# A change to a kernel

A Trainium2 kernel in raw Bass. Each change is traced through the code before it is run; then its result is given, and at the end why.

## The inputs

The reference program's inputs, by name, type and shape:

~~~text
x: float32 [16, 112, 256]
ctx_512: float32 [16, 375, 128]
L0_xattn_Wq: float32 [256, 256]
L0_xattn_bq: float32 [256]
L0_xattn_Wk: float32 [128, 256]
L0_xattn_bk: float32 [256]
L0_xattn_Wv: float32 [128, 256]
L0_xattn_bv: float32 [256]
L0_ffn_weight: float8_e4m3fn [256, 256]
L0_ffn_weight_scale: float32 []
L0_ffn_bias: float32 [256]
~~~

## The kernel

This version passes the check below.

~~~python
import concourse.bass as bass
from concourse import mybir
from contextlib import ExitStack
B, Q, DX = 16, 112, 256
K, DC = 375, 128
KP, KJ = 125, 3
PAIRS = B // 2
XC = DX // 128
FP8_MAX = 448.0
EPS = 1e-5
AMAX_FLOOR = 1e-12
CENTRE = -float(DX)
PAST = 2
XB_AT = ((), (0,), (1, 2), (3,), (4, 5), (6,), (7,)) + ((),) * 6
GROUPS = (range(0, 1), range(1, 2), range(2, 3), range(3, 4), range(4, 6), range(6, PAIRS))
def pairs_in(g):
    return slice(GROUPS[g].start, GROUPS[g].stop)
X_WHOLE = range(2, PAIRS - 1)
def x_landed(g):
    return 16 * sum(2 if n in X_WHOLE else 1 for n in GROUPS[g])
def groups_with(p):
    return sum(1 for pairs in GROUPS if pairs.start <= p.n)
class Pair:
    def __init__(self, half, k):
        self.half, self.k = half, k
    def back(self, pairs):
        return Pair(self.half, self.k - pairs)
    @property
    def n(self):
        return 2 * self.half + self.k
    @property
    def side(self):
        return self.k % 2
    @property
    def turn(self):
        return self.half + self.k // 2
    def exists(self):
        return not isinstance(self.half, int) or 0 <= self.n < PAIRS
def count(p, per=1, h=None, before=0):
    return 2 * per * p.half + (per * (p.k + PAST) + (per if h is None else h + 1) - before)
def xattn_ffn_kernel(nc, x, ctx, ctx_t, wq_t, wk_t, wv, bq, bv, w_t, w_scale, bias, out):
    fp32, bf16 = mybir.dt.float32, mybir.dt.bfloat16
    u8, u16, u32 = mybir.dt.uint8, mybir.dt.uint16, mybir.dt.uint32
    ALU, ACT, AX = mybir.AluOpType, mybir.ActivationFunctionType, mybir.AxisListType
    stack = ExitStack()
    with stack:
        def sb(name, shape, dt=fp32):
            return stack.enter_context(nc.sbuf_tensor(name, shape, dt))
        def ps(name, shape, dt=fp32):
            return stack.enter_context(nc.psum_tensor(name, shape, dt))
        def sem(name):
            return stack.enter_context(nc.semaphore(name))
        ident = sb("ident", [128, 128])
        ident_b = sb("ident_b", [128, 128], bf16)
        warm = sb("warm", [128, 512], bf16)
        wq_ts = sb("wq_ts", [128, XC, DX])
        wk_ts = sb("wk_ts", [128, XC, DC])
        bq_s = sb("bq_s", [128, XC])
        wqk = sb("wqk", [128, XC, DC])
        bqk = sb("bqk", [128, 1])
        wv_s = sb("wv_s", [128, DX])
        bv_b = sb("bv_b", [Q, DX])
        bias_b = sb("bias_b", [Q, DX])
        ws_s = sb("ws_s", [Q, 1])
        ws_neg = sb("ws_neg", [Q, 1])
        eps_s = sb("eps_s", [Q, 1])
        w8 = sb("w8", [128, XC, DX], u8)
        w_bits = sb("w_bits", [128, XC, DX], u16)
        w_mag = sb("w_mag", [128, XC, DX], u16)
        w_sign = sb("w_sign", [128, XC, DX], u16)
        w_sub = sb("w_sub", [128, XC, DX], bf16)
        w_abs = sb("w_abs", [128, XC, DX], bf16)
        w_b = sb("w_b", [128, XC, DX], bf16)
        x_s = sb("x_s", [128, PAIRS, 2, DX])
        ctx_s = sb("ctx_s", [128, PAIRS, 2, KJ, DC])
        ctx_ts = sb("ctx_ts", [DC, PAIRS, 2, K])
        stats_1 = sb("stats_1", [Q, PAIRS, 2, 6])
        moments_1 = sb("moments_1", [Q, PAIRS, 2, 2])
        log_var_1 = sb("log_var_1", [Q, PAIRS, 2])
        rstd_1 = sb("rstd_1", [Q, PAIRS, 2])
        neg_mean_1 = sb("neg_mean_1", [Q, PAIRS, 2])
        def two(name, shape, dt=fp32):
            return [sb(f"{name}_{i}", shape, dt) for i in range(2)]
        xn = two("xn", [Q, 2, DX])
        xn_t = two("xn_t", [128, XC, 2 * Q])
        tq_t = two("tq_t", [DC, 2, Q])
        xb = sb("xb", [Q, PAIRS, 2, DX])
        x1 = two("x1", [Q, 2, DX])
        x1b = two("x1b", [Q, 2, DX])
        sum_2 = two("sum_2", [Q, 2])
        xc = two("xc", [Q, 2, DX])
        square_sum = two("square_sum", [Q, 2])
        log_var_2 = two("log_var_2", [Q, 2])
        rstd_2 = two("rstd_2", [Q, 2])
        abs_max = two("abs_max", [Q, 2])
        q_step = two("q_step", [Q, 2])
        q_scale = two("q_scale", [Q, 2])
        out_scale = two("out_scale", [Q, 2])
        magnitude = two("magnitude", [Q, 2, DX], bf16)
        magic = two("magic", [Q, 2, DX], bf16)
        shifted = two("shifted", [Q, 2, DX])
        quant = two("quant", [Q, 2, DX], bf16)
        quant_t = two("quant_t", [128, XC, 2, Q], bf16)
        out_s = two("out_s", [Q, 2, DX])
        neg_max = sb("neg_max", [Q, 4])
        row_sum = sb("row_sum", [Q, 4])
        row_inv = sb("row_inv", [Q, 4])
        probs = two("probs", [Q, K])
        probs_t = two("probs_t", [KP, KJ, Q])
        pc_t = two("pc_t", [DC, Q])
        squares = sb("squares", [Q, DX])
        ps_x = ps("ps_x", [128, 512])
        ps_s = [ps(f"ps_s{i}", [128, 512]) for i in range(2)]
        ps_p = ps("ps_p", [128, 512])
        ps_o = [ps(f"ps_o{i}", [128, 512]) for i in range(2)]
        ps_q = ps("ps_q", [128, 1024], bf16)
        ps_f = ps("ps_f", [128, 512])
        wqk_in, bq_in, wv_in, w8_in = sem("wqk_in"), sem("bq_in"), sem("wv_in"), sem("w8_in")
        bv_in, bias_in, ws_in = sem("bv_in"), sem("bias_in"), sem("ws_in")
        x_in = [sem(f"x_in{i}") for i in range(len(GROUPS))]
        stats_ready, moments_ready = sem("stats_ready"), sem("moments_ready")
        neg_mean_1_ready = sem("neg_mean_1_ready")
        log_var_1_ready, rstd_1_ready = sem("log_var_1_ready"), sem("rstd_1_ready")
        ctx_in = [sem(f"ctx_in{i}") for i in range(PAIRS)]
        ctx_t_in = [sem(f"ctx_t_in{i}") for i in range(PAIRS)]
        stored = [sem(f"stored{i}") for i in range(2)]
        ident_set, ident_ready, wqk_made, wqk_ready = sem("ident_set"), sem("ident_ready"), sem("wqk_made"), sem("wqk_ready")
        eps_ready, ws_ready, w_step = sem("eps_ready"), sem("ws_ready"), sem("w_step")
        warm_set, second_quant_ready, first_xn_ready = sem("warm_set"), sem("second_quant_ready"), sem("first_xn_ready")
        counted = {"dve": [], "act": [], "pool": [], "pe": []}
        def counting(engine, name, per=1):
            counted[engine].append((sem(name), per))
            return counted[engine][-1][0]
        def start_counts(engine, name):
            for s, per in counted[name]:
                engine.sem_inc(s, PAST * per)
        pc_ready = counting("dve", "pc_ready", 2)
        max_ready = counting("dve", "max_ready", 2)
        inv_ready = counting("dve", "inv_ready")
        x1_ready = counting("dve", "x1_ready", 2)
        abs_max_ready = counting("dve", "abs_max_ready")
        q_step_ready = counting("dve", "q_step_ready")
        q_scale_ready = counting("dve", "q_scale_ready")
        out_scale_ready = counting("dve", "out_scale_ready")
        magic_ready = counting("dve", "magic_ready")
        shifted_ready = counting("dve", "shifted_ready", 2)
        out_ready = counting("dve", "out_ready", 2)
        xt_ready = counting("act", "xt_ready")
        tq_ready = counting("act", "tq_ready")
        probs_ready = counting("act", "probs_ready", 2)
        probs_t_ready = counting("act", "probs_t_ready", 2)
        square_sum_ready = counting("act", "square_sum_ready", 2)
        log_var_2_ready = counting("act", "log_var_2_ready")
        rstd_2_ready = counting("act", "rstd_2_ready")
        magnitude_ready = counting("act", "magnitude_ready", 2)
        quant_t_ready = counting("act", "quant_t_ready")
        xn_ready = counting("pool", "xn_ready")
        xb_ready = counting("pool", "xb_ready")
        xc_ready = counting("pool", "xc_ready", 2)
        x1b_ready = counting("pool", "x1b_ready")
        quant_ready = counting("pool", "quant_ready")
        xt_made = counting("pe", "xt_made")
        tq_made = counting("pe", "tq_made")
        scores_made = counting("pe", "scores_made", 2)
        probs_t_made = counting("pe", "probs_t_made", 2)
        pc_made = counting("pe", "pc_made", 2)
        attn_made = counting("pe", "attn_made", 2)
        quant_t_made = counting("pe", "quant_t_made")
        linear_made = counting("pe", "linear_made")
        ctx_rows = ctx.rearrange("(n h) (p j) d -> n p h j d", h=2, j=KJ)
        ctx_flat = ctx.rearrange("b k d -> (b k) d")
        ctx_cols = ctx_t.rearrange("(n h) d k -> n d h k", h=2)
        x_flat = x.rearrange("b q d -> (b q) d")
        x_all = x.rearrange("(n h) q d -> q n h d", h=2)
        out_rows = out.rearrange("(n h) q d -> n q h d", h=2)
        KP0 = 112
        LAST_LAG = 5
        def pipeline(engine, steps):
            for u in range(PAIRS + LAST_LAG):
                steps(Pair(0, u))
        def in_step(u, n):
            return isinstance(u.half, int) and u.n == n
        def is_last(p):
            return isinstance(p.half, int) and p.n == PAIRS - 1
        def run(stage, p, *h):
            if p.exists():
                stage(p, *h)
        block = stack.enter_context(nc.Block())
        @block.sync
        def _(sp):
            def load_x(g):
                for n in GROUPS[g]:
                    if n not in X_WHOLE:
                        sp.dma_start(x_s[0:Q, n], x_all[:, n]).then_inc(x_in[g], 16)
                    else:
                        for h in range(2):
                            first = (2 * n + h) * Q
                            sp.dma_start(x_s[:, n, h], x_flat[first:first + 128]).then_inc(x_in[g], 16)
            def load_ctx_t(n):
                sp.dma_start(ctx_ts[:, n], ctx_cols[n]).then_inc(ctx_t_in[n], 16)
            def load_ctx(n):
                if n < PAIRS - 1:
                    for h in range(2):
                        first = (2 * n + h) * K
                        sp.dma_start(ctx_s[:, n, h], ctx_flat[first:first + 128 * KJ].rearrange("(p j) d -> p j d", j=KJ))\
                            .then_inc(ctx_in[n], 16)
                    return
                sp.dma_start(ctx_s[0:KP0, n], ctx_rows[n, 0:KP0]).then_inc(ctx_in[n], 16)
                sp.dma_start(ctx_s[KP0:KP, n], ctx_rows[n, KP0:KP]).then_inc(ctx_in[n], 16)
            def store(p):
                sp.wait_ge(out_ready, count(p, 2))
                sp.dma_start(out_rows[p.n], out_s[p.side][:]).then_inc(stored[p.side], 16)
            load_x(0)
            sp.dma_start(wk_ts[:], wk_t.rearrange("(c p) n -> p c n", p=128)).then_inc(wqk_in, 16)
            sp.dma_start(wq_ts[:], wq_t.rearrange("(c p) n -> p c n", p=128)).then_inc(wqk_in, 16)
            sp.dma_start(bq_s[:], bq).then_inc(bq_in, 16)
            load_x(1)
            load_ctx_t(0)
            load_x(2)
            sp.dma_start(bv_b[:], bv.rearrange("(a n) -> a n", a=1).broadcast_to([Q, DX])).then_inc(bv_in, 16)
            load_ctx(0)
            load_x(3)
            sp.dma_start(wv_s[:], wv).then_inc(wv_in, 16)
            sp.dma_start(w8[:], w_t.rearrange("(c p) n -> p c n", p=128)).then_inc(w8_in, 16)
            load_ctx_t(1)
            load_ctx(1)
            load_x(4)
            load_ctx_t(2)
            load_ctx(2)
            load_x(5)
            sp.dma_start(bias_b[:], bias.rearrange("(a n) -> a n", a=1).broadcast_to([Q, DX])).then_inc(bias_in, 16)
            sp.dma_start(ws_s[:], w_scale.broadcast_to([Q, 1])).then_inc(ws_in, 16)
            for n in range(3, PAIRS):
                load_ctx_t(n)
                load_ctx(n)
            for n in range(PAIRS):
                store(Pair(0, n))
            for i in range(2):
                sp.wait_ge(stored[i], 16 * (1 + PAIRS // 2))
        @block.gpsimd
        def _(pool):
            def normalise_1(p):
                pool.wait_ge(neg_mean_1_ready, groups_with(p))
                pool.wait_ge(rstd_1_ready, groups_with(p))
                pool.wait_ge(xt_made, count(p.back(2)))
                for h in range(1 if p.n == 0 else 2):
                    last = pool.tensor_scalar(xn[p.side][:, h], x_s[0:Q, p.n, h], neg_mean_1[:, p.n, h:h + 1],
                                              rstd_1[:, p.n, h:h + 1], ALU.add, ALU.mult)
                last.then_inc(xn_ready, 1)
            def add_bv(p):
                pool.wait_ge(bv_in, 16)
                pool.wait_ge(x_in[groups_with(p) - 1], x_landed(groups_with(p) - 1))
                pool.tensor_tensor(xb[:, p.n], x_s[0:Q, p.n], bv_b[:].unsqueeze(1).broadcast_to([Q, 2, DX]),
                                   ALU.add).then_inc(xb_ready, 1)
            def centre_2(p, h):
                pool.wait_ge(x1_ready, count(p, 2, h))
                pool.wait_ge(square_sum_ready, count(p.back(2), 2))
                pool.wait_ge(shifted_ready, count(p.back(2), 2))
                pool.tensor_scalar(xc[p.side][:, h], x1[p.side][:, h], CENTRE, sum_2[p.side][:, h:h + 1],
                                   ALU.mult, ALU.add).then_inc(xc_ready, 1)
            def add_bias(p):
                pool.wait_ge(bias_in, 16)
                pool.wait_ge(x1_ready, count(p, 2))
                pool.wait_ge(out_ready, count(p.back(2), 2))
                pool.tensor_tensor(x1b[p.side][:], x1[p.side][:], bias_b[:].unsqueeze(1).broadcast_to([Q, 2, DX]),
                                   ALU.add).then_inc(x1b_ready, 1)
            def unshift(p):
                batches = 1 if is_last(p) else 2
                pool.wait_ge(shifted_ready, count(p, 2, batches - 1))
                pool.wait_ge(quant_t_made, count(p.back(2)))
                pool.tensor_tensor(quant[p.side][:, 0:batches], shifted[p.side][:, 0:batches],
                                   magic[p.side][:, 0:batches], ALU.subtract).then_inc(quant_ready, 1)
            def steps(u):
                run(centre_2, u.back(4), 0)
                run(centre_2, u.back(4), 1)
                run(unshift, u.back(5))
                run(add_bias, u.back(5))
                run(normalise_1, u)
                for n in XB_AT[u.n]:
                    add_bv(Pair(0, n))
            start_counts(pool, "pool")
            for m in (ident, ident_b):
                pool.memset(m[:], 0.0).then_inc(ident_set, 1)
            for n, m in enumerate((ident, ident_b)):
                pool.wait_ge(ident_set, n + 1)
                pool.affine_select(out=m[:], in_=m[:], compare_op=ALU.not_equal, fill=1.0, base=0,
                                   pattern=[[-1, 128]], channel_multiplier=1).then_inc(ident_ready, 1)
            pipeline(pool, steps)
        @block.scalar
        def _(act):
            def take_rstd_1(g):
                act.wait_ge(moments_ready, g + 1)
                act.activation(log_var_1[:, pairs_in(g)], moments_1[:, pairs_in(g), :, 1], ACT.Ln,
                               bias=eps_s[:, 0:1]).then_inc(log_var_1_ready, 1)
                act.wait_ge(log_var_1_ready, g + 1)
                act.activation(rstd_1[:, pairs_in(g)], log_var_1[:, pairs_in(g)], ACT.Exp,
                               scale=-0.5).then_inc(rstd_1_ready, 1)
            def evict_wqk():
                act.wait_ge(wqk_made, 1)
                act.activation(wqk[:], ps_s[0][:, 0:XC * DC], ACT.Copy).then_inc(wqk_ready, 1)
            def evict_bqk():
                act.wait_ge(wqk_made, 2)
                act.activation(bqk[:], ps_s[1][:, 0:1], ACT.Copy).then_inc(wqk_ready, 1)
            def evict_xt(p):
                act.wait_ge(xt_made, count(p))
                act.wait_ge(tq_made, count(p.back(2)))
                act.activation(xn_t[p.side][:], ps_x[:, 0:XC * 2 * Q], ACT.Copy).then_inc(xt_ready, 1)
            def evict_tq(p):
                act.wait_ge(tq_made, count(p))
                act.wait_ge(wqk_ready, 2)
                act.wait_ge(scores_made, count(p.back(2), 2))
                act.activation(tq_t[p.side][:], ps_x[:, 0:2 * Q], ACT.Identity, bias=bqk[:, 0:1]).then_inc(tq_ready, 1)
            def exp(p, h):
                slot = 2 * p.side + h
                act.wait_ge(max_ready, count(p, 2, h))
                act.wait_ge(probs_t_made, count(p.back(1), 2, h))
                act.activation(probs[h][:], ps_s[h][0:Q, 0:K], ACT.Exp, bias=neg_max[:, slot:slot + 1],
                               accum_out=row_sum[:, slot:slot + 1]).then_inc(probs_ready, 1)
            def evict_probs_t(p, h):
                act.wait_ge(probs_t_made, count(p, 2, h))
                act.wait_ge(pc_made, count(p.back(1), 2, h))
                act.activation(probs_t[h][:], ps_p[0:KP, 0:KJ * Q], ACT.Copy).then_inc(probs_t_ready, 1)
            def sum_squares(p, h):
                act.wait_ge(xc_ready, count(p, 2, h))
                act.wait_ge(square_sum_ready, count(p, 2, h, before=1))
                act.activation(squares[:], xc[p.side][:, h], ACT.Square,
                               accum_out=square_sum[p.side][:, h:h + 1]).then_inc(square_sum_ready, 1)
            def take_log_2(p):
                act.wait_ge(square_sum_ready, count(p, 2))
                act.activation(log_var_2[p.side][:], square_sum[p.side][:], ACT.Ln, bias=eps_s[:, 0:1],
                               scale=1.0 / (DX * CENTRE * CENTRE)).then_inc(log_var_2_ready, 1)
            def take_rstd_2(p):
                act.wait_ge(log_var_2_ready, count(p))
                act.wait_ge(out_scale_ready, count(p.back(2)))
                act.activation(rstd_2[p.side][:], log_var_2[p.side][:], ACT.Exp, scale=-0.5).then_inc(rstd_2_ready, 1)
            def take_magnitude(p, h):
                act.wait_ge(q_scale_ready, count(p))
                act.wait_ge(magic_ready, count(p.back(2)))
                act.activation(magnitude[p.side][:, h], xc[p.side][:, h], ACT.Abs,
                               scale=q_scale[p.side][:, h:h + 1]).then_inc(magnitude_ready, 1)
            def evict_quant_t(p):
                act.wait_ge(quant_t_made, count(p))
                act.wait_ge(linear_made, count(p.back(2)))
                act.activation(quant_t[p.side][:], ps_q[:, 0:XC * 2 * Q], ACT.Copy).then_inc(quant_t_ready, 1)
            def steps(u):
                if in_step(u, 0):
                    take_rstd_1(0)
                    evict_wqk()
                run(exp, u.back(1), 0)
                run(take_log_2, u.back(3))
                run(take_rstd_2, u.back(4))
                run(evict_xt, u)
                if in_step(u, 0):
                    evict_bqk()
                    take_rstd_1(1)
                run(evict_probs_t, u.back(1), 0)
                run(exp, u.back(1), 1)
                run(evict_quant_t, u.back(4))
                run(evict_tq, u)
                if in_step(u, 0):
                    take_rstd_1(2)
                if in_step(u, 1):
                    take_rstd_1(3)
                if in_step(u, 2):
                    take_rstd_1(4)
                if in_step(u, 4):
                    take_rstd_1(5)
                run(sum_squares, u.back(2), 0)
                run(sum_squares, u.back(2), 1)
                run(evict_probs_t, u.back(1), 1)
                run(take_magnitude, u.back(2), 0)
                run(take_magnitude, u.back(2), 1)
            act.preload_act_table_set("natural_log_exp_and_others")
            start_counts(act, "act")
            act.wait_ge(eps_ready, 1)
            pipeline(act, steps)
        @block.vector
        def _(dve):
            def take_moments_1(g):
                dve.wait_ge(x_in[g], x_landed(g))
                for n in GROUPS[g]:
                    for h in range(2):
                        last = dve.bn_stats(stats_1[:, n, h], x_s[0:Q, n, h])
                last.then_inc(stats_ready, 1)
                dve.wait_ge(stats_ready, g + 1)
                for n in GROUPS[g]:
                    for h in range(2):
                        last = dve.bn_aggr(moments_1[:, n, h], stats_1[:, n, h])
                last.then_inc(moments_ready, 1)
                dve.wait_ge(moments_ready, g + 1)
                dve.tensor_scalar(neg_mean_1[:, pairs_in(g)], moments_1[:, pairs_in(g), :, 0], -1.0, None,
                                  ALU.mult).then_inc(neg_mean_1_ready, 1)
            def normalise_first_second():
                dve.wait_ge(neg_mean_1_ready, 1)
                dve.wait_ge(rstd_1_ready, 1)
                dve.tensor_scalar(xn[0][:, 1], x_s[0:Q, 0, 1], neg_mean_1[:, 0, 1:2], rstd_1[:, 0, 1:2],
                                  ALU.add, ALU.mult).then_inc(first_xn_ready, 1)
            def evict_pc(p, h):
                dve.wait_ge(pc_made, count(p, 2, h))
                dve.wait_ge(attn_made, count(p.back(1), 2, h))
                dve.tensor_copy(pc_t[h][:], ps_o[h][:, 0:Q]).then_inc(pc_ready, 1)
            def row_max(p, h):
                slot = 2 * p.side + h
                dve.wait_ge(scores_made, count(p, 2, h))
                dve.tensor_reduce(neg_max[:, slot:slot + 1], ps_s[h][0:Q, 0:K], AX.X, ALU.max,
                                  negate=True).then_inc(max_ready, 1)
            def invert_sums(p):
                at = slice(2 * p.side, 2 * p.side + 2)
                dve.wait_ge(probs_ready, count(p, 2))
                dve.reciprocal(row_inv[:, at], row_sum[:, at]).then_inc(inv_ready, 1)
            def residual_1(p, h):
                slot = 2 * p.side + h
                dve.wait_ge(attn_made, count(p, 2, h))
                dve.wait_ge(inv_ready, count(p))
                dve.wait_ge(xb_ready, count(p))
                dve.wait_ge(xc_ready, count(p.back(2), 2))
                dve.wait_ge(x1b_ready, count(p.back(2)))
                dve.scalar_tensor_tensor(x1[p.side][:, h], ps_o[h][0:Q, DC:DC + DX], row_inv[:, slot:slot + 1],
                                         xb[:, p.n, h], ALU.mult, ALU.add,
                                         accum_out=sum_2[p.side][:, h:h + 1]).then_inc(x1_ready, 1)
            def take_abs_max(p):
                dve.wait_ge(xc_ready, count(p, 2))
                dve.tensor_reduce(abs_max[p.side][:], xc[p.side][:], AX.X, ALU.max,
                                  apply_absolute_value=True).then_inc(abs_max_ready, 1)
            def take_q_step(p):
                dve.wait_ge(abs_max_ready, count(p))
                dve.tensor_scalar(q_step[p.side][:], abs_max[p.side][:], -CENTRE * AMAX_FLOOR * EPS ** 0.5,
                                  1.0 / FP8_MAX, ALU.max, ALU.mult).then_inc(q_step_ready, 1)
            def take_q_scale(p):
                dve.wait_ge(q_step_ready, count(p))
                dve.wait_ge(magnitude_ready, count(p.back(2), 2))
                dve.reciprocal(q_scale[p.side][:], q_step[p.side][:]).then_inc(q_scale_ready, 1)
            def take_out_scale(p):
                dve.wait_ge(rstd_2_ready, count(p))
                dve.scalar_tensor_tensor(out_scale[p.side][:], q_step[p.side][:], ws_neg[:, 0:1], rstd_2[p.side][:],
                                         ALU.mult, ALU.mult).then_inc(out_scale_ready, 1)
            def take_magic(p):
                dve.wait_ge(magnitude_ready, count(p, 2))
                dve.wait_ge(quant_ready, count(p.back(2)))
                dve.tensor_scalar(magic[p.side][:], magnitude[p.side][:], 1.5 * 2.0 ** -6, 2.0 ** 20,
                                  ALU.max, ALU.mult).then_inc(magic_ready, 1)
            def shift(p, h):
                dve.wait_ge(magic_ready, count(p))
                dve.scalar_tensor_tensor(shifted[p.side][:, h], xc[p.side][:, h], q_scale[p.side][:, h:h + 1],
                                         magic[p.side][:, h], ALU.mult, ALU.add).then_inc(shifted_ready, 1)
            def unshift_second(p):
                dve.wait_ge(shifted_ready, count(p, 2))
                dve.wait_ge(quant_t_made, count(p.back(2)))
                dve.tensor_tensor(quant[p.side][:, 1], shifted[p.side][:, 1], magic[p.side][:, 1],
                                  ALU.subtract).then_inc(second_quant_ready, 1)
            def residual_2(p, h):
                dve.wait_ge(linear_made, count(p))
                dve.wait_ge(x1b_ready, count(p))
                dve.wait_ge(out_scale_ready, count(p))
                dve.wait_ge(stored[p.side], 16 * (p.turn + 1))
                dve.scalar_tensor_tensor(out_s[p.side][:, h], ps_f[0:Q, h * DX:(h + 1) * DX],
                                         out_scale[p.side][:, h:h + 1], x1b[p.side][:, h],
                                         ALU.mult, ALU.add).then_inc(out_ready, 1)
            def after_step(i):
                dve.wait_ge(w_step, i)
            def decode_weights():
                dve.wait_ge(w8_in, 16)
                dve.tensor_copy(w_bits[:], w8[:]).then_inc(w_step, 1)
                after_step(1)
                dve.tensor_scalar(w_mag[:], w_bits[:], 0x7F, 4, ALU.bitwise_and, ALU.logical_shift_left).then_inc(w_step, 1)
                dve.tensor_scalar(w_sign[:], w_bits[:], 0x80, 8, ALU.bitwise_and, ALU.logical_shift_left).then_inc(w_step, 1)
                after_step(2)
                dve.tensor_scalar(w_sub[:], w_mag[:], 7.0 * 2 ** 4, 2.0 ** -13, ALU.min, ALU.mult).then_inc(w_step, 1)
            def finish_weights():
                after_step(4)
                dve.scalar_tensor_tensor(w_abs[:], w_mag[:].bitcast(bf16), 2.0 ** 120, w_sub[:],
                                         ALU.mult, ALU.max).then_inc(w_step, 1)
                after_step(5)
                dve.tensor_tensor(w_b[:].bitcast(u16), w_abs[:].bitcast(u16), w_sign[:],
                                  ALU.bitwise_or).then_inc(w_step, 1)
            def scale_weight_scale():
                dve.wait_ge(ws_in, 16)
                dve.tensor_scalar(ws_neg[:], ws_s[:], 1.0 / CENTRE, None, ALU.mult).then_inc(ws_ready, 1)
                dve.wait_ge(ws_ready, 1)
            def steps(u):
                if in_step(u, 0):
                    take_moments_1(0)
                    normalise_first_second()
                    take_moments_1(1)
                    take_moments_1(2)
                run(residual_2, u.back(4), 0)
                run(row_max, u, 0)
                run(row_max, u, 1)
                if in_step(u, 0):
                    take_moments_1(3)
                    decode_weights()
                run(residual_2, u.back(4), 1)
                run(take_magic, u.back(2))
                run(evict_pc, u.back(1), 1)
                run(residual_1, u.back(1), 0)
                run(shift, u.back(2), 0)
                run(residual_1, u.back(1), 1)
                run(shift, u.back(2), 1)
                if is_last(u.back(2)):
                    unshift_second(u.back(2))
                run(invert_sums, u)
                if in_step(u, 1):
                    take_moments_1(4)
                if in_step(u, 2):
                    scale_weight_scale()
                    finish_weights()
                if in_step(u, 3):
                    take_moments_1(5)
                run(take_out_scale, u.back(3))
                run(take_abs_max, u.back(1))
                run(evict_pc, u, 0)
                run(take_q_step, u.back(1))
                run(take_q_scale, u.back(1))
            dve.memset(warm[:], 0.0).then_inc(warm_set, 1)
            start_counts(dve, "dve")
            for i in range(2):
                dve.sem_inc(stored[i], 16)
            dve.memset(eps_s[:], EPS).then_inc(eps_ready, 1)
            pipeline(dve, steps)
        @block.tensor
        def _(pe):
            def keep_warm(products):
                for _ in range(products):
                    pe.matmul(ps_f[:], warm[:, 0:128], warm[:], start=True, stop=True)
            def transpose_x(p):
                pe.wait_ge(xn_ready, count(p))
                if p.n == 0:
                    pe.wait_ge(first_xn_ready, 1)
                pe.wait_ge(tq_ready, count(p.back(1)))
                for c in range(XC):
                    for h in range(2):
                        at = (2 * c + h) * Q
                        last = pe.transpose(ps_x[:, at:at + Q], xn[p.side][:, h, 128 * c:128 * (c + 1)], ident[0:Q, 0:Q])
                last.then_inc(xt_made, 1)
            def project(p):
                pe.wait_ge(wqk_ready, 1)
                pe.wait_ge(xt_ready, count(p))
                for c in range(XC):
                    last = pe.matmul(ps_x[:, 0:2 * Q], wqk[:, c], xn_t[p.side][:, c], start=c == 0, stop=c == XC - 1)
                last.then_inc(tq_made, 1)
            def score(p, h):
                pe.wait_ge(tq_ready, count(p))
                pe.wait_ge(ctx_t_in[p.n], 16)
                pe.wait_ge(probs_ready, count(p.back(1), 2, h))
                pe.matmul(ps_s[h][0:Q, 0:K], tq_t[p.side][:, h], ctx_ts[:, p.n, h], start=True, stop=True)\
                    .then_inc(scores_made, 1)
            def transpose_probs(p, h):
                pe.wait_ge(probs_ready, count(p, 2, h))
                pe.wait_ge(probs_t_ready, count(p, 2, h, before=1))
                for j in range(KJ):
                    last = pe.transpose(ps_p[0:KP, j * Q:(j + 1) * Q], probs[h][:, j * KP:(j + 1) * KP], ident[0:Q, 0:Q])
                last.then_inc(probs_t_made, 1)
            def attend(p, h):
                pe.wait_ge(probs_t_ready, count(p, 2, h))
                pe.wait_ge(ctx_in[p.n], 32)
                pe.wait_ge(x1_ready, count(p.back(1), 2, h))
                for j in range(KJ):
                    last = pe.matmul(ps_o[h][:, 0:Q], ctx_s[0:KP, p.n, h, j], probs_t[h][:, j], start=j == 0, stop=j == KJ - 1)
                last.then_inc(pc_made, 1)
            def value(p, h):
                pe.wait_ge(wv_in, 16)
                pe.wait_ge(pc_ready, count(p, 2, h))
                pe.matmul(ps_o[h][0:Q, DC:DC + DX], pc_t[h][:], wv_s[:], start=True, stop=True).then_inc(attn_made, 1)
            def transpose_quant(p):
                pe.wait_ge(quant_ready, count(p))
                if is_last(p):
                    pe.wait_ge(second_quant_ready, 1)
                pe.wait_ge(quant_t_ready, count(p.back(1)))
                for c in range(XC):
                    for h in range(2):
                        at = (2 * c + h) * Q
                        last = pe.transpose(ps_q[:, at:at + Q], quant[p.side][:, h, 128 * c:128 * (c + 1)], ident_b[0:Q, 0:Q])
                last.then_inc(quant_t_made, 1)
            def linear(p):
                pe.wait_ge(w_step, 6)
                pe.wait_ge(quant_t_ready, count(p))
                pe.wait_ge(out_ready, count(p.back(1), 2))
                for h in range(2):
                    for c in range(XC):
                        last = pe.matmul(ps_f[0:Q, h * DX:(h + 1) * DX], quant_t[p.side][:, c, h], w_b[:, c],
                                         start=c == 0, stop=c == XC - 1)
                last.then_inc(linear_made, 1)
            def steps(u):
                run(score, u.back(1), 0)
                run(score, u.back(1), 1)
                run(transpose_x, u)
                if in_step(u, 0):
                    make_bqk()
                    keep_warm(2)
                run(attend, u.back(2), 1)
                run(value, u.back(2), 0)
                run(transpose_quant, u.back(4))
                run(transpose_probs, u.back(1), 0)
                run(value, u.back(2), 1)
                run(project, u)
                if in_step(u, 0):
                    keep_warm(1)
                run(attend, u.back(1), 0)
                run(transpose_probs, u.back(1), 1)
                run(linear, u.back(4))
            def make_bqk():
                pe.wait_ge(bq_in, 16)
                for e in range(XC):
                    last = pe.matmul(ps_s[1][:, 0:1], wk_ts[:, e], bq_s[:, e:e + 1], start=e == 0, stop=e == XC - 1)
                last.then_inc(wqk_made, 1)
            start_counts(pe, "pe")
            pe.wait_ge(warm_set, 1)
            keep_warm(7)
            pe.wait_ge(wqk_in, 32)
            for i in range(XC):
                for e in range(XC):
                    last = pe.matmul(ps_s[0][:, i * DC:(i + 1) * DC], wq_ts[:, e, 128 * i:128 * (i + 1)], wk_ts[:, e],
                                     start=e == 0, stop=e == XC - 1)
            last.then_inc(wqk_made, 1)
            pe.wait_ge(ident_ready, 2)
            pipeline(pe, steps)
def kernel(x, ctx_512, L0_xattn_Wq, L0_xattn_bq, L0_xattn_Wk, L0_xattn_bk, L0_xattn_Wv, L0_xattn_bv,
           L0_ffn_weight, L0_ffn_weight_scale, L0_ffn_bias):
    import numpy as np
    import concourse.bacc as bacc
    from concourse.bass_utils import run_bass_kernel_spmd
    ctx = np.asarray(ctx_512)
    arrays = {
        "x": np.asarray(x),
        "ctx": ctx,
        "ctx_t": ctx.reshape(B, KP, KJ, DC).transpose(0, 3, 2, 1).reshape(B, DC, K),
        "wq_t": np.asarray(L0_xattn_Wq).T,
        "wk_t": np.asarray(L0_xattn_Wk).T,
        "wv": np.asarray(L0_xattn_Wv),
        "bq": np.asarray(L0_xattn_bq).reshape(XC, 128).T,
        "bv": np.asarray(L0_xattn_bv),
        "w_t": np.asarray(L0_ffn_weight).T.view(np.uint8),
        "w_scale": np.asarray(L0_ffn_weight_scale).reshape(1, 1),
        "bias": np.asarray(L0_ffn_bias),
    }
    arrays = {f"in_{k}": np.ascontiguousarray(v) for k, v in arrays.items()}
    nc = bacc.Bacc("TRN2", target_bir_lowering=False, num_devices=1)
    args = [nc.dram_tensor(k, v.shape, mybir.dt.from_np(v.dtype), kind="ExternalInput").ap() for k, v in arrays.items()]
    args.append(nc.dram_tensor("out_0", (B, Q, DX), mybir.dt.float32, kind="ExternalOutput").ap())
    xattn_ffn_kernel(nc, *args)
    return run_bass_kernel_spmd(nc, [arrays], core_ids=[0]).results[0]["out_0"]
~~~

## The check

Each version is built for the chip and then run in the instruction-level simulator with its race detector on. The run must end, and the outputs must be finite and agree with the reference within bounds. A version can fail by a data race, a semaphore race, a deadlock, NaN or inf, wrong values, a read of memory that it has not written, or a refusal by the build. The simulator fills memory that was never written with NaN and refuses most reads of bytes that still belong to an earlier tile.

## Change 1, to the kernel above

~~~diff
--- before.py
+++ after.py
@@ -134,14 +134,14 @@
         def start_counts(engine, name):
             for s, per in counted[name]:
                 engine.sem_inc(s, PAST * per)
-        pc_ready = counting("dve", "pc_ready", 2)
+        pc_ready = [counting("act", "pc_ready_0"), counting("act", "pc_ready_1")]
         max_ready = counting("dve", "max_ready", 2)
         inv_ready = counting("dve", "inv_ready")
         x1_ready = counting("dve", "x1_ready", 2)
         abs_max_ready = counting("dve", "abs_max_ready")
         q_step_ready = counting("dve", "q_step_ready")
         q_scale_ready = counting("dve", "q_scale_ready")
-        out_scale_ready = counting("dve", "out_scale_ready")
+        out_scale_ready = counting("pool", "out_scale_ready")
         magic_ready = counting("dve", "magic_ready")
         shifted_ready = counting("dve", "shifted_ready", 2)
         out_ready = counting("dve", "out_ready", 2)
@@ -258,6 +258,15 @@
                 pool.wait_ge(shifted_ready, count(p.back(2), 2))
                 pool.tensor_scalar(xc[p.side][:, h], x1[p.side][:, h], CENTRE, sum_2[p.side][:, h:h + 1],
                                    ALU.mult, ALU.add).then_inc(xc_ready, 1)
+            def take_out_scale(p):
+                pool.wait_ge(ws_ready, 1)
+                pool.wait_ge(rstd_2_ready, count(p))
+                pool.wait_ge(q_step_ready, count(p))
+                pool.wait_ge(out_ready, count(p.back(2), 2))
+                for h in range(2):
+                    last = pool.tensor_scalar(out_scale[p.side][:, h:h + 1], q_step[p.side][:, h:h + 1], ws_neg[:, 0:1],
+                                              rstd_2[p.side][:, h:h + 1], ALU.mult, ALU.mult)
+                last.then_inc(out_scale_ready, 1)
             def add_bias(p):
                 pool.wait_ge(bias_in, 16)
                 pool.wait_ge(x1_ready, count(p, 2))
@@ -271,6 +280,7 @@
                 pool.tensor_tensor(quant[p.side][:, 0:batches], shifted[p.side][:, 0:batches],
                                    magic[p.side][:, 0:batches], ALU.subtract).then_inc(quant_ready, 1)
             def steps(u):
+                run(take_out_scale, u.back(6))
                 run(centre_2, u.back(4), 0)
                 run(centre_2, u.back(4), 1)
                 run(unshift, u.back(5))
@@ -320,6 +330,10 @@
                 act.wait_ge(probs_t_made, count(p, 2, h))
                 act.wait_ge(pc_made, count(p.back(1), 2, h))
                 act.activation(probs_t[h][:], ps_p[0:KP, 0:KJ * Q], ACT.Copy).then_inc(probs_t_ready, 1)
+            def evict_pc(p, h):
+                act.wait_ge(pc_made, count(p, 2, h))
+                act.wait_ge(attn_made, count(p.back(1), 2, h))
+                act.activation(pc_t[h][:], ps_o[h][:, 0:Q], ACT.Copy).then_inc(pc_ready[h], 1)
             def sum_squares(p, h):
                 act.wait_ge(xc_ready, count(p, 2, h))
                 act.wait_ge(square_sum_ready, count(p, 2, h, before=1))
@@ -353,6 +367,7 @@
                 if in_step(u, 0):
                     evict_bqk()
                     take_rstd_1(1)
+                run(evict_pc, u.back(2), 1)
                 run(evict_probs_t, u.back(1), 0)
                 run(exp, u.back(1), 1)
                 run(evict_quant_t, u.back(4))
@@ -368,6 +383,7 @@
                 run(sum_squares, u.back(2), 0)
                 run(sum_squares, u.back(2), 1)
                 run(evict_probs_t, u.back(1), 1)
+                run(evict_pc, u.back(1), 0)
                 run(take_magnitude, u.back(2), 0)
                 run(take_magnitude, u.back(2), 1)
             act.preload_act_table_set("natural_log_exp_and_others")
@@ -395,10 +411,6 @@
                 dve.wait_ge(rstd_1_ready, 1)
                 dve.tensor_scalar(xn[0][:, 1], x_s[0:Q, 0, 1], neg_mean_1[:, 0, 1:2], rstd_1[:, 0, 1:2],
                                   ALU.add, ALU.mult).then_inc(first_xn_ready, 1)
-            def evict_pc(p, h):
-                dve.wait_ge(pc_made, count(p, 2, h))
-                dve.wait_ge(attn_made, count(p.back(1), 2, h))
-                dve.tensor_copy(pc_t[h][:], ps_o[h][:, 0:Q]).then_inc(pc_ready, 1)
             def row_max(p, h):
                 slot = 2 * p.side + h
                 dve.wait_ge(scores_made, count(p, 2, h))
@@ -430,10 +442,6 @@
                 dve.wait_ge(q_step_ready, count(p))
                 dve.wait_ge(magnitude_ready, count(p.back(2), 2))
                 dve.reciprocal(q_scale[p.side][:], q_step[p.side][:]).then_inc(q_scale_ready, 1)
-            def take_out_scale(p):
-                dve.wait_ge(rstd_2_ready, count(p))
-                dve.scalar_tensor_tensor(out_scale[p.side][:], q_step[p.side][:], ws_neg[:, 0:1], rstd_2[p.side][:],
-                                         ALU.mult, ALU.mult).then_inc(out_scale_ready, 1)
             def take_magic(p):
                 dve.wait_ge(magnitude_ready, count(p, 2))
                 dve.wait_ge(quant_ready, count(p.back(2)))
@@ -491,7 +499,6 @@
                     decode_weights()
                 run(residual_2, u.back(4), 1)
                 run(take_magic, u.back(2))
-                run(evict_pc, u.back(1), 1)
                 run(residual_1, u.back(1), 0)
                 run(shift, u.back(2), 0)
                 run(residual_1, u.back(1), 1)
@@ -506,9 +513,7 @@
                     finish_weights()
                 if in_step(u, 3):
                     take_moments_1(5)
-                run(take_out_scale, u.back(3))
                 run(take_abs_max, u.back(1))
-                run(evict_pc, u, 0)
                 run(take_q_step, u.back(1))
                 run(take_q_scale, u.back(1))
             dve.memset(warm[:], 0.0).then_inc(warm_set, 1)
@@ -559,7 +564,7 @@
                 last.then_inc(pc_made, 1)
             def value(p, h):
                 pe.wait_ge(wv_in, 16)
-                pe.wait_ge(pc_ready, count(p, 2, h))
+                pe.wait_ge(pc_ready[h], count(p))
                 pe.matmul(ps_o[h][0:Q, DC:DC + DX], pc_t[h][:], wv_s[:], start=True, stop=True).then_inc(attn_made, 1)
             def transpose_quant(p):
                 pe.wait_ge(quant_ready, count(p))
~~~

### Trace

1. Hunks in order.
   - `pc_ready`: one DVE semaphore with two increments per pair becomes two ACT semaphores with one each. `out_scale_ready`: DVE list to pool list.
   - gpsimd: new `take_out_scale(p)`, reading `q_step`, `ws_neg`, `rstd_2` and writing `out_scale`.
   - gpsimd steps: `run(take_out_scale, u.back(6))` goes first.
   - scalar: new `evict_pc(p, h)`, reading `ps_o[h]` and writing `pc_t[h]`; steps call it at `u.back(2), 1` and `u.back(1), 0`.
   - vector: both functions and their three calls are removed.
   - tensor: `value` waits `pc_ready[h]` for `count(p)`.

2. Semaphore starts. `start_counts` adds `PAST * per`, so `pc_ready_0`, `pc_ready_1` and `out_scale_ready` each start at 2, now from ACT and pool. `count(p)` is p.k + 3: pair 0 needs 3, pair 3 needs 6, pair 7 needs 10. One increment per pair matches `per=1`. The lists are consumed when the engine blocks run, after all `counting` calls, so the new entries are included.

3. `evict_pc` on ACT. Its input is PSUM fp32, its output SBUF fp32 `pc_t[h]`, and `ACT.Copy` already serves `evict_probs_t` in the same way. The Trainium skill lists PSUM as readable by ScalarE, and Copy as filler in every table set.
   Could it collide in bank `ps_o[h]`? PE writes columns 0:Q in `attend(p, h)`, which waits `x1_ready` for pair p-1, half h, so the DVE read of the previous pair is finished. ACT waits `pc_made` of p before reading. PE's `value(p, h)` writes that bank after `pe.wait_ge(pc_ready[h], count(p))`, and DVE's `residual_1(p, h)` waits `attn_made`. The accesses form a chain, and no two engines overlap there. Overwriting `pc_t[h]` is held by `act.wait_ge(attn_made, count(p.back(1), 2, h))`.

4. Queue order for `evict_pc`. Does ACT's position starve PE? PE step u issues score(u-1), transpose_x(u), attend(u-2, 1), value(u-2, 0), and later attend(u-1, 0) and transpose_probs(u-1, 1). ACT step u issues exp(u-1, 0), evict_xt(u), evict_pc(u-2, 1), evict_probs_t(u-1, 0), ..., evict_probs_t(u-1, 1), evict_pc(u-1, 0).
   At u = 2: attend(0, 1) needs evict_probs_t(0, 1) of ACT step 1; value(0, 0) needs evict_pc(0, 0) of ACT step 1, whose attend(0, 0) is in PE step 1. Then evict_pc(0, 1) meets attend(0, 1). At u = 9, attend(7, 1) and evict_pc(7, 1) both exist. No cycle appears.

5. Operands of pool `take_out_scale`. All are SBUF fp32: a [Q, 1] tensor and two [Q, 1] pointer scalars of one dtype, like `normalise_1`'s form. No PSUM is involved. `ws_neg` is written by `scale_weight_scale` at DVE step 2 and covered by `pool.wait_ge(ws_ready, 1)`. Only the second half's instruction increments. Pool's lanes treat each instruction's own partitions, and both instructions use the same Q partitions, so each core finishes half 0 before half 1.

6. Suspicion: is `q_step[side]` overwritten by DVE's `take_q_step(p+2)` before pool reads pair p? Formerly DVE order, together with `take_q_step`'s wait on `abs_max_ready`, separated them, and `take_q_step` has no wait on `out_scale_ready`. But it follows `take_abs_max(p+2)` through `abs_max_ready`, and that waits `xc_ready` of p+2. Pool issues `centre_2` of p+2 in step p+6 (`u.back(4)`), behind `take_out_scale` of p at the front of that step. GpSimd is strict FIFO per core, and both instructions cover the same partitions, so the increment of `xc_ready` implies the earlier reads are done. The lag of 6 holds this order. The other overwrites are covered directly: `out_scale` by `pool.wait_ge(out_ready, count(p.back(2), 2))`, and `rstd_2` by ACT's wait on `out_scale_ready` of p-2.

7. Does the late pool position make a cycle in the middle, say p = 2? `take_out_scale(2)` is in pool step 8 and needs `rstd_2` of 2 from ACT step 6, which sits behind exp(5, 0). That needs row_max(5, 0) in DVE step 5, behind residual_2(1, 0), which needs out_scale(1) from pool step 7. That needs rstd_2(1) in ACT step 5, behind exp(4, 0), and so on downward. Pool step 7 then needs centre_2(3), unshift(2), add_bias(2) and normalise_1(7), whose sources are DVE step 4, PE step 5 and the statistics of group 5. The dependence descends, and at p = 0 it ends in `out_ready` of pair -2, satisfied by the start count 4.

8. Now the last trips. `LAST_LAG = 5`, and `pipeline` runs `for u in range(PAIRS + LAST_LAG)`, so u = 0..12. Does `u.back(6)` reach pair 7? At u = 6 it is pair 0; at u = 9, pair 3; at u = 12, pair 6. Pair 7 would need u = 13, which does not occur. `exists()` filters only -6..-1 at the front. So pool runs `take_out_scale` seven times, and apart from `start_counts`, which increments its semaphore, no other code writes `out_scale` or increments its semaphore after the removals.

9. Consequence. `out_scale_ready` ends at 2 + 7 = 9. DVE's step 11 runs `residual_2` of pair 7 (`u.back(4)`), half 0, with `dve.wait_ge(out_scale_ready, count(p))`, which is 7 + 2 + 1 = 10. It never passes. `out_ready` therefore stays at 4 + 14 = 18, and SP's store of pair 7 waits for `count(p, 2)` = 20. Its final wait on `stored[1]` then cannot be met either. `take_rstd_2(7)` only needs out_scale of pair 5 and still runs.

10. Weighing. The PSUM and `q_step` orders hold through the waits quoted above, and operands and counts are legal. The missing thirteenth pool trip for pair 7 does not depend on schedule: DVE stalls at 9 against 10, before any output of the last pair. The forecast is a deadlock.

Verdict before the run: it deadlocks (chance of passing: 2 in 100).

### Result

The version deadlocked.

~~~text
DeadlockException: Deadlock detected!
simulate(): machine quiescent with 5 timeline(s) still parked — deadlock:
  Core 0: DVE is stuck at I-1181 (EventSemaphore, just before kernel.py:464): out_scale_ready (Sem154) is 9 and must be >= 10. Everything found on this core that adds to it has run; PL I-350 (TensorScalarPtr, kernel.py:267) is the last in program order.
  Core 0: SP is stuck at I-112 (DMACopy, kernel.py:212): out_ready (Sem157) is 18 and must be >= 20. DVE I-1182 (TensorScalarPtr, kernel.py:464) would add 1, but comes 1 instruction after I-1181, where DVE is stuck; 1 more instruction would add to it.
  Core 0: PL is stuck at I-1706 (EventSemaphore, just after kernel.py:274): barrier_Pool_Activation_PE_DVE_SP_gather (Sem96) is 2 and must be >= 4. DVE I-1701 (Drain, just after kernel.py:464) would add 1, but comes 6 instructions after I-1181, where DVE is stuck; 1 more instruction would add to it.
  Core 0: PE is stuck at I-1700 (EventSemaphore, just after kernel.py:585): barrier_Pool_Activation_PE_DVE_SP_release (Sem97) is 0 and must be >= 1. PL I-1707 (EventSemaphore) would add 4, but comes 1 instruction after I-1706, where PL is stuck.
  Core 0: ACT is stuck at I-1698 (EventSemaphore, just after kernel.py:358): barrier_Pool_Activation_PE_DVE_SP_release (Sem97) is 0 and must be >= 1. PL I-1707 (EventSemaphore) would add 4, but comes 1 instruction after I-1706, where PL is stuck.
~~~

## Trying a fix

Steps 8 and 9 found it: `run(take_out_scale, u.back(6))` never reaches pair 7, so `out_scale_ready` is 9 against 10 and `out_ready` 18 against 20. A thirteenth-index trip is needed, so `LAST_LAG` must become 6 and `XB_AT[u.n]` needs a fourteenth entry.

~~~diff
--- before.py
+++ after.py
@@ -12,5 +12,5 @@
 CENTRE = -float(DX)
 PAST = 2
-XB_AT = ((), (0,), (1, 2), (3,), (4, 5), (6,), (7,)) + ((),) * 6
+XB_AT = ((), (0,), (1, 2), (3,), (4, 5), (6,), (7,)) + ((),) * 7
 GROUPS = (range(0, 1), range(1, 2), range(2, 3), range(3, 4), range(4, 6), range(6, PAIRS))
 def pairs_in(g):
@@ -175,5 +175,5 @@
         out_rows = out.rearrange("(n h) q d -> n q h d", h=2)
         KP0 = 112
-        LAST_LAG = 5
+        LAST_LAG = 6
         def pipeline(engine, steps):
             for u in range(PAIRS + LAST_LAG):
~~~

Trip 13 runs only pool's `take_out_scale` of pair 7; every other stage there is filtered by `exists()`. Its inputs do not depend on the stalled `residual_2`, so `out_scale_ready` reaches 10 and the last store can go. `XB_AT` then holds 14 entries, so its index stays legal. The order that protects `q_step` is unchanged. The remaining risk is a race report or wrong values that the deadlock hid, which looks small. Chance of passing: 91 in 100.

The patched version passed the check.

The run confirms that both edits together pass the check; it was not made on a chip. The patch cures the fault and gives up no part of the change. Neither edit was tested alone.

The cause says "`LAST_LAG` must become 6", but a separate pool call for pair 7 at the end of u = 12 could supply the missing count, not run.

## Why change 1 failed

The trip count must cover the largest lag. The rule comes from the code: `pipeline` stops at `PAIRS + LAST_LAG`, whichever lag a stage is called with.

Before the change, `run(take_out_scale, u.back(3))` handled pair 7 at u = 10, and the largest lag was 5, so the same bound sufficed. A chip would hang too, since no instruction ever adds the missing count; the Trainium skill, in Debugging Trainium Hangs, lists unsatisfiable semaphore waits as a cause.

The trace in hindsight. The forecast before the first run was right. Step 8 decided it by running the loop to u = 12 and pair 6, and step 9 by its counts, which the message prints exactly.

Step 10 is false in "The missing thirteenth pool trip": u = 0 to 12 is already thirteen trips, and the missing one, u = 13, is the fourteenth.

The pass of the patched version, which keeps the moved stages, agrees with steps 3 to 7 in the simulator; it settles nothing about the chip. The trace named no second fault, and the run showed none.

To carry over. When a stage moves to a larger lag in an unrolled pipeline, check that the shared trip count still reaches the last pair at that lag, and that any table indexed by the trip number grows with it.
